# A change to a kernel

A Trainium2 kernel in raw Bass. Each change is traced through the code before it is run; then its result is given, and at the end why.

## The inputs

From the reference program:

~~~python
kernel_name = 'mk_gps_d1_gnn_r16_56a22f'
~~~

The reference program's inputs, by name, type and shape:

~~~text
x: float32 [3125, 256]
src: int32 [103125]
dst: int32 [103125]
edge_attr_5: float32 [103125, 5]
node_type_19: int32 [3125]
L0_gnn_Wk: float32 [19, 256, 192]
L0_gnn_bk: float32 [19, 192]
L0_gnn_Wq: float32 [19, 256, 192]
L0_gnn_bq: float32 [19, 192]
L0_gnn_Wv: float32 [19, 256, 192]
L0_gnn_bv: float32 [19, 192]
L0_gnn_Wa: float32 [19, 512, 256]
L0_gnn_ba: float32 [19, 256]
L0_gnn_gamma: float32 [19, 256]
L0_gnn_beta: float32 [19, 256]
L0_gnn_w_time: float32 [32]
L0_gnn_b_time: float32 [32]
L0_mix_wq: float32 [256, 256]
L0_mix_bq: float32 [256]
L0_mix_wk: float32 [256, 256]
L0_mix_bk: float32 [256]
L0_mix_wv: float32 [256, 256]
L0_mix_bv: float32 [256]
L0_mix_wo: float32 [256, 256]
L0_mix_bo: float32 [256]
L0_ffn_gate_w: float32 [256, 16]
L0_ffn_gate_b: float32 [16]
L0_ffn_w1: float32 [16, 256, 512]
L0_ffn_b1: float32 [16, 512]
L0_ffn_w2: float32 [16, 512, 256]
L0_ffn_b2: float32 [16, 256]
L0_ffn_gamma: float32 [256]
L0_ffn_beta: float32 [256]
~~~

## The kernel

This version passes the check below. Parts that the changes do not touch are left out, as marked.

~~~python
from contextlib import ExitStack, contextmanager
import numpy as np
import concourse.bass as bass
from concourse import mybir
F32 = mybir.dt.float32
BF16 = mybir.dt.bfloat16
I32 = mybir.dt.int32
ALU = mybir.AluOpType
ACT = mybir.ActivationFunctionType
AX = mybir.AxisListType
P = 128
N = 3125
D = 256
NB = (N + P - 1) // P
NP = NB * P
LAST = N - (NB - 1) * P
E = 103125
ET = (E + P - 1) // P
EP = ET * P
ELAST = E - (P - 1) * ET
TYPES = 19
TD = 32
PROJ = 192
HEADS = 4
DK = 56
VW = HEADS * DK
QKV = 2 * PROJ + DK
S = 4
ITEM = S * P
GUARD = ITEM
DIR_ROWS = EP + GUARD
# ... lines 32 to 38 stand in the diff
TABLE_ROWS = NP + P
BIG = 2.0 ** 100
MAGIC = 12582912.0
SCALE = 1.0 / float(np.sqrt(DK))
EPS = 1e-5
CHUNK = 13
EXPERTS = 16
FF = 512
MH = 8
MD = D // MH
class Chain:
    def __init__(self, eng, sem):
        self.eng, self.sem, self.n, self.term = eng, sem, 0, 0
    def __call__(self, ins):
        ins.then_inc(self.sem, 1)
        self.n += 1
        self.eng.wait_ge(self.sem, self.term + self.n)
    @contextmanager
    def loop(self, count, per):
        start = self.n
        with self.eng.Fori(0, count) as i:
            self.term = i * per
            yield i
            assert self.n - start == per, (self.n - start, per)
        self.n, self.term = start + per * count, 0
class Tick:
    def __init__(self, eng, sem, step, first, name):
        self.eng, self.sem, self.step = eng, sem, step
        self.reg = eng.alloc_register(name)
        eng.reg_mov(self.reg, first)
    def __call__(self, value=None):
        self.eng.wait_ge(self.sem, self.reg if value is None else value)
        self.eng.reg_add(self.reg, self.reg, self.step)
def bc(ap, axis, count):
    shape = list(ap.shape)
    shape.insert(axis, count)
    return ap.unsqueeze(axis).broadcast_to(shape)
def layer_norm(nc, link, act, src, sq, out, mean, var, std, s_var, s_std, turn):
    link(nc.vector.tensor_reduce(mean, src, AX.X, ALU.add))
    link(nc.vector.tensor_scalar(mean, mean, -1.0 / D, None, ALU.mult))
    link(nc.vector.tensor_tensor(out, src, bc(mean, 2, D), ALU.add))
    link(nc.vector.tensor_tensor(sq, out, out, ALU.mult))
    nc.vector.tensor_reduce(var, sq, AX.X, ALU.add).then_inc(s_var, 1)
    link.eng.wait_ge(s_std, turn)
    link(nc.vector.reciprocal(std, std))
    link(nc.vector.tensor_tensor(out, out, bc(std, 2, D), ALU.mult))
def build(nc, a, out):
    with ExitStack() as whole:
        def keep(name, shape, dt=F32):
            return whole.enter_context(nc.sbuf_tensor(name, shape, dt))
        rec_d = nc.dram_tensor("records", [DIRS * DIR_ROWS, REC], F32, kind="Internal").ap()
# ... lines 90 to 92 left out
        consts = keep("consts", [P, 4])
        ident = keep("ident", [P, P])
        identb = keep("identb", [P, P], BF16)
        iota = keep("iota", [P, P])
        types = keep("types", [P, NP])
        xn = keep("xn", [P, NB, D])
        with ExitStack() as edges:
            def hold(name, shape, dt=F32):
                return edges.enter_context(nc.sbuf_tensor(name, shape, dt))
            qtab = hold("qtab", [P, NB, DK])
            item_blk = hold("item_blk", [P, NI], I32)
            item_qblk = hold("item_qblk", [P, NI], I32)
            item_row = hold("item_row", [P, NI], I32)
            item_base = hold("item_base", [P, NI])
            prepare(nc, a, rec_d, kv_d, mix_d, consts, ident, identb, iota, qtab,
                    item_blk, item_qblk, item_row, item_base, types, xn)
            messages(nc, a, rec_d, kv_d, agg_d, consts, ident, identb, iota, qtab,
                     item_blk, item_qblk, item_row, item_base)
        finish(nc, a, agg_d, mix_d, consts, ident, types, xn, out)
def prepare(nc, a, rec_d, kv_d, mix_d, consts, ident, identb, iota, qtab,
            item_blk, item_qblk, item_row, item_base, types, xn):
    with ExitStack() as ctx:
        def sb(name, shape, dt=F32):
            return ctx.enter_context(nc.sbuf_tensor(name, shape, dt))
        def ps(name, shape, dt=F32):
            return ctx.enter_context(nc.psum_tensor(name, shape, dt))
        def sem(name):
            return ctx.enter_context(nc.semaphore(name))
        work = sb("work", [P, 2, ET])
        ends_i = work[:, :, :].bitcast(I32)
# ... lines 123 to 125 left out
        mask = sb("mask", [P, ET], I32)
        scan, rank = work[:, 0, :], work[:, 1, :]
        pos = sb("pos", [P, 2, ET], I32)
# ... lines 129 to 132 left out
        small = sb("small", [P, 8, SLOTS])
        small_i = sb("small_i", [P, SLOTS], I32)
        items = work[:, :, :].rearrange("p a t -> p (a t)")[:, 0:3 * NI].rearrange("p (a n) -> p a n", a=3)
        item_n = sb("item_n", [P, NI])
        item_ni = sb("item_ni", [P, NI], I32)
        before = sb("before", [P, P])
        ones = sb("ones", [P, P])
        stage = [sb(f"stage{i}", [P, CHUNK, REC]) for i in range(2)]
        spos = [sb(f"spos{i}", [P, CHUNK], I32) for i in range(2)]
        guard = sb("guard", [P, S, REC])
# ... lines 143 to 145 left out
        WK = sb("WK", [P, 2, TYPES, QKV])
        wq_raw = sb("wq_raw", [P, TYPES, PROJ])
        types_i = xnT[:, 0, :].bitcast(I32)
        attr = wq_raw[:, :, :].rearrange("p a b -> p (a b)")
        bias = sb("bias", [TYPES, QKV])
# ... lines 151 to 153 left out
        pidx_i = sb("pidx_i", [P, 1], I32)
        iota_i = sb("iota_i", [P, P], I32)
# ... lines 156 to 158 left out
        def carve(shape, rows=P):
            size = int(np.prod(shape))
            lo, place[0] = place[0], place[0] + size
            v = WK[:, :, :, :].rearrange("p a b c -> p (a b c)")[0:rows, lo:lo + size]
            names = "abc"[:len(shape)]
            return v.rearrange(f"p ({' '.join(names)}) -> p {' '.join(names)}", **dict(zip(names, shape)))
# ... lines 165 to 190 left out
        s_w = sem("s_w")
# ... lines 192 to 236 left out
        def _(sp):
# ... lines 238 to 250 left out
            for kc in range(2):
                sp.dma_start(WK[:, kc, :, 0:PROJ], a["L0_gnn_Wk"][:, kc * P:kc * P + P, :].rearrange("t i o -> i t o")).then_inc(s_w, 16)
                sp.dma_start(WK[:, kc, :, PROJ:2 * PROJ], a["L0_gnn_Wv"][:, kc * P:kc * P + P, :].rearrange("t i o -> i t o")).then_inc(s_w, 16)
            sp.dma_start(bias[:, 0:PROJ], a["L0_gnn_bk"]).then_inc(s_w, 16)
            sp.dma_start(bias[:, PROJ:2 * PROJ], a["L0_gnn_bv"]).then_inc(s_w, 16)
            sp.dma_start(bq_raw[:, :], a["L0_gnn_bq"]).then_inc(s_w, 16)
# ... lines 257 to 274 left out
        def _(pool):
# ... lines 276 to 282 left out
            nc.gpsimd.iota(iota_i[:, :], pattern=[[1, P]], base=0, channel_multiplier=0).then_inc(s_iota, 1)
            nc.gpsimd.iota(pidx_i[:, :], pattern=[[0, 1]], base=0, channel_multiplier=1).then_inc(s_iota, 1)
            nc.gpsimd.iota(item_ni[:, :], pattern=[[1, NI]], base=0, channel_multiplier=0).then_inc(s_iota, 1)
# ... lines 286 to 292 left out
            for d in range(DIRS):
                pool.wait_ge(s_pos, d + 1)
                centre, other = (1, 0) if d == 0 else (0, 1)
                cols = [(0, ends[:, centre, :]), (1, ends[:, other, :]), (2, logs[:, 1 + d, :]),
                        (3, logs[:, 2 - d, :]), (4, logs[:, 0, :])]
                def fill(u, c, first):
                    if not first:
                        nscat[u]()
                    for n, v in cols:
                        nc.gpsimd.tensor_copy(stage[u][:, :, n], v[:, bass.ds(c * CHUNK, CHUNK)]).then_inc(s_copied, 1)
                    nc.gpsimd.tensor_copy(spos[u][:, :], pos[:, d, bass.ds(c * CHUNK, CHUNK)]).then_inc(s_copied, 1)
# ... lines 304 to 317 left out
        def _(act):
# ... lines 319 to 321 left out
            nc.scalar.activation(logs[:, :, :], at[:, 0:3, :], ACT.Ln, bias=1.0).then_inc(s_log, 1)
            act.wait_ge(s_var, 1)
            nc.scalar.activation(stat[:, 2, :], stat[:, 1, :], ACT.Sqrt, bias=consts[:, 0:1], scale=1.0 / D).then_inc(s_std, 1)
            turned = Tick(act, s_psT, 1, 1, "turned")
            with act.Fori(0, NB) as b:
                turned()
                nc.scalar.copy(xnT[:, :, bass.ds(b * P, P)], psT).then_inc(s_xT, 1)
            act.wait_ge(s_gout, 48)
            with act.Fori(0, NB) as b:
# ... lines 331 to 340 left out
                nc.scalar.copy(qtab[:, bass.ds(b, 1), TD:DK], psK[:, 2 * PROJ:2 * PROJ + lo].unsqueeze(1)).then_inc(s_kvrow, 1)
                act.wait_ge(s_kvrow, b + 1)
                act.dma_start(kv_d[bass.ds(b * P, P), :], kv_row[:, :]).then_inc(s_kvout, 16)
            act.wait_ge(s_kvout, NB * 16)
            with act.Fori(0, NB) as b:
                act.wait_ge(s_kz, b + 1)
                nc.scalar.activation(fk[:, 1, 0:D], fk[:, 0, 0:D], ACT.Exp).then_inc(s_kexp, 1)
            with act.Fori(0, NB) as b:
                act.wait_ge(s_qz, b + 1)
                nc.scalar.activation(fk[:, 1, 0:D], fk[:, 0, 0:D], ACT.Exp).then_inc(s_qexp, 1)
# ... lines 351 to 356 left out
                act.dma_start(mix_d[bass.ds(b * P, P), :], mrow[:, :]).then_inc(s_mout, 16)
            act.wait_ge(s_mout, NB * 16)
        @block.vector
        def _(dve):
# ... lines 361 to 365 left out
            nc.vector.memset(xnT[:, 0, :].bitcast(I32), -1).then_inc(s_clear, 1)
# ... lines 367 to 370 left out
            nc.vector.memset(consts[:, 3:4], 1.0).then_inc(s_clear, 1)
# ... lines 372 to 378 left out
            for d in range(DIRS):
                centre = 1 - d
# ... lines 381 to 383 left out
                for k in range(KB):
                    link(nc.vector.tensor_scalar(mask[:, :], key[:, :], float(k), None, ALU.is_equal))
                    link(nc.vector.tensor_tensor_scan(scan, mask[:, :], mask[:, :], 0.0, ALU.add, ALU.max))
                    last = nc.vector.tensor_copy(tot[:, d, k:k + 1], scan[:, ET - 1:ET])
                    if k == KB - 1:
                        last.then_inc(s_tot, 1)
# ... lines 390 to 424 left out
            link(nc.vector.tensor_scalar(items[:, 1, :], items[:, 1, :], float(SLOTS - 1), None, ALU.min))
# ... lines 426 to 428 left out
            nc.vector.tensor_copy(item_blk[:, :], items[:, 1, :])
            nc.vector.tensor_copy(item_qblk[:, :], items[:, 2, :])
            link(nc.vector.tensor_scalar(item_base[:, :], items[:, 2, :], float(P), None, ALU.mult))
# ... lines 432 to 436 left out
            with dve.Fori(0, NB) as b:
                dve.wait_ge(s_psT, b)
                nc.vector.tensor_copy(xs[:, :], xn[:, bass.ds(b, 1), :].rearrange("p b d -> p (b d)")).then_inc(s_xs, 1)
            def head_sum(dst, src):
                link(nc.vector.tensor_tensor(dst, src[..., 0:DK], src[..., DK:2 * DK], ALU.add))
                link(nc.vector.tensor_tensor(dst, dst, src[..., 2 * DK:3 * DK], ALU.add))
                link(nc.vector.tensor_tensor(dst[..., 0:PROJ - 3 * DK], dst[..., 0:PROJ - 3 * DK], src[..., 3 * DK:PROJ], ALU.add))
# ... lines 444 to 447 left out
            dve.wait_ge(s_w, 16 * 7)
            head_sum(bias[:, 2 * PROJ:QKV], bq_raw[:, :])
            nc.vector.memset(rn[:, :], 0.0).then_inc(s_wsum, 1)
            dve.wait_ge(s_xT, NB)
            with dve.Fori(0, NB) as b:
                cols = bass.ds(b * P, P)
                dve.wait_ge(s_mm, b * TYPES)
                nc.vector.tensor_scalar(one_t[:, :], types[0:TYPES, cols], pidx[0:TYPES, :], None, ALU.is_equal).then_inc(s_mask, 1)
                for t in range(TYPES):
                    dve.wait_ge(s_mm, b * TYPES + max(t - 2, 0))
                    nc.vector.scalar_tensor_tensor(xm[t % 3][:, :, :], bc(types[:, cols], 1, 2), float(t), xnT[:, :, cols],
                                                   ALU.is_equal, ALU.mult).then_inc(s_mask, 1)
# ... lines 460 to 463 left out
            with link.loop(NB, 1) as b:
# ... lines 465 to 472 left out
            for c in range(2):
                for h in range(4):
                    r = slice(h * MD, h * MD + MD)
                    nc.vector.tensor_copy(kvm[r, c, h * MD:h * MD + MD], psV[c][r, c * P + h * MD:c * P + h * MD + MD])
                    last = nc.vector.tensor_copy(kvm[r, c, P + h:P + h + 1], psV[c][r, D:D + 1])
            last.then_inc(s_kvm, 1)
            with link.loop(NB, 4) as b:
                dve.wait_ge(s_qps, b + 1)
                link(nc.vector.tensor_tensor(fk[:, 0, D:2 * D].rearrange("p (c n) -> p c n", c=2), psQ, bc(mb[:, :], 2, P), ALU.add))
# ... lines 482 to 490 left out
                nc.vector.tensor_tensor(mo[:, :].rearrange("p (h d) -> p h d", h=MH), psO[:, 0, 0:D].rearrange("p (h d) -> p h d", h=MH),
                                        bc(rn[:, :], 2, MD), ALU.mult).then_inc(s_mo, 1)
        @block.tensor
        def _(pe):
# ... lines 495 to 500 left out
            with pe.Fori(0, NB) as b:
# ... lines 502 to 507 left out
            with pe.Fori(0, NB) as b:
                pe.wait_ge(s_mask, b * (TYPES + 1) + 1)
                pe.wait_ge(s_kvrow, b)
                nc.tensor.matmul(psK[:, 0:QKV], one_t[:, :], bias[:, :], start=True, stop=False)
                for t in range(TYPES):
                    pe.wait_ge(s_mask, b * (TYPES + 1) + t + 2)
                    nc.tensor.matmul(psK[:, 0:QKV], xm[t % 3][:, 0, :], WK[:, 0, t, :], start=False, stop=False)
                    mm = nc.tensor.matmul(psK[:, 0:QKV], xm[t % 3][:, 1, :], WK[:, 1, t, :], start=False, stop=t == TYPES - 1)
                    mm.then_inc(s_mm, 1)
            pe.wait_ge(s_mw, 16 * 8)
            for b in range(NB):
# ... lines 519 to 522 left out
                for n in range(2):
                    for c in range(2):
                        nc.tensor.matmul(psM[:, n, :], xnT[:, c, cols], mw[:, 1 + n, c, :], start=c == 0, stop=False)
                    mm = nc.tensor.matmul(psM[:, n, :], ones[0:1, :], mbr[:, n, :], start=False, stop=True)
                mm.then_inc(s_kzps, 1)
                pe.wait_ge(s_vf, b + 1)
                for c in range(2):
                    mm = nc.tensor.matmul(psV[c][:, 0:D + 1], kf[0:rows, c * P:c * P + P], vf[0:rows, :], start=b == 0, stop=b == NB - 1)
                mm.then_inc(s_kf, 1)
            pe.wait_ge(s_kvm, 1)
            with pe.Fori(0, NB) as b:
                cols = bass.ds(b * P, P)
                for m in range(2):
                    for c in range(2):
                        mm = nc.tensor.matmul(psQ[:, m, :], mw[:, 0, c, m * P:m * P + P], xnT[:, c, cols], start=c == 0, stop=c == 1)
                mm.then_inc(s_qps, 1)
                pe.wait_ge(s_qT, b + 1)
                pe.wait_ge(s_mo, b)
                for c in range(2):
                    nc.tensor.matmul(psO[:, 0, c * P:c * P + P], qT[:, c, :], kvm[:, c, 0:P], start=True, stop=True)
                    mm = nc.tensor.matmul(psM[:, 1, c * 4:c * 4 + 4], qT[:, c, :], kvm[:, c, P:P + 4], start=True, stop=True)
                mm.then_inc(s_ops, 1)
                pe.wait_ge(s_mo, b + 1)
                pe.wait_ge(s_moTs, b)
                nc.tensor.transpose(psT[:, 0, :], mo[:, 0:P], ident[:, :])
                nc.tensor.transpose(psT[:, 1, :], mo[:, P:D], ident[:, :]).then_inc(s_moT, 1)
                pe.wait_ge(s_moTs, b + 1)
                pe.wait_ge(s_mrow, b)
                for c in range(2):
                    nc.tensor.matmul(psO[:, 1, 0:D], moT[:, c, :], mw[:, 3, c, :], start=c == 0, stop=False)
                nc.tensor.matmul(psO[:, 1, 0:D], ones[0:1, :], mbr[:, 2, :], start=False, stop=True).then_inc(s_mops, 1)
# ... lines 554 to 587 stand in the diff
def messages(nc, a, rec_d, kv_d, agg_d, consts, ident, identb, iota, qtab,
             item_blk, item_qblk, item_row, item_base):
    with ExitStack() as ctx:
        def sb(name, shape, dt=F32):
            return ctx.enter_context(nc.sbuf_tensor(name, shape, dt))
        def ps(name, shape, dt=F32):
# ... lines 594 to 619 stand in the diff
        z = sb("z", [P, S, HEADS])
# ... lines 621 to 627 stand in the diff
        wt = sb("wt", [P, 2, TD])
        den = sb("den", [P, SLOTS, HEADS])
        psOT = ps("psOT", [P, 2 * S, P], BF16)[:, 0:S, :]
        psX = ps("psX", [PARTS * HEADS, 2 * S, P], BF16)[:, 0:S, :]
# ... lines 632 to 644 stand in the diff
        s_fr = sem("s_fr")
        s_sin = sem("s_sin")
        s_oh = sem("s_oh")
        s_noh = sem("s_noh")
        s_ot = sem("s_ot")
        s_oht = sem("s_oht")
        s_qg = sem("s_qg")
        s_att = sem("s_att")
        s_x = sem("s_x2")
        s_attT = sem("s_attT")
        s_b = [sem(f"s_b{h}") for h in range(HEADS)]
        s_m = sem("s_m")
        s_alpha = sem("s_alpha")
        s_mg = sem("s_mg")
        s_z = sem("s_z")
        s_w = sem("s_w2")
        s_pay = sem("s_pay")
        s_agg = sem("s_agg")
        s_acc = sem("s_acc")
        s_sum = sem("s_sum")
        s_out = sem("s_out2")
        block = ctx.enter_context(nc.Block())
        @block.sync
        def _(sp):
            sp.dma_start(wt[:, 0, :], a["L0_gnn_w_time"].rearrange("(o n) -> o n", o=1).broadcast_to([P, TD])).then_inc(s_wt, 16)
            sp.dma_start(wt[:, 1, :], a["L0_gnn_b_time"].rearrange("(o n) -> o n", o=1).broadcast_to([P, TD])).then_inc(s_wt, 16)
            def load(it):
# ... lines 672 to 680 stand in the diff
            sp.wait_ge(s_sum, 2)
            sp.dma_start(agg_d.rearrange("(b p) d -> p b d", p=P), acc[:, 0:NB, 0:D]).then_inc(s_out, 16)
# ... lines 683 to 695 stand in the diff
                for j in range(S):
                    pool.indirect_dma_start(out=kv[u][:, j, TD:TD + 2 * PROJ], out_offset=None, in_=kv_d,
# ... lines 698 to 704 stand in the diff
                nc.gpsimd.tensor_tensor(ph[u][:, :, :, :].rearrange("p s e d -> p (s e) d"), ph[u][:, :, :, :].rearrange("p s e d -> p (s e) d"),
                                        bc(wt[:, 1, :], 1, 3 * S), ALU.add).then_inc(s_ph, 1)
            each_item(pool, gather)
# ... lines 708 to 750 stand in the diff
            link(nc.vector.tensor_reduce(selc[:, :], ident[0:PARTS * HEADS, 0:PARTS * HEADS].rearrange("k (a h) -> k h a", a=PARTS), AX.X, ALU.add))
            nc.vector.tensor_copy(sel[:, :, :], bc(selc[:, :], 2, P))
            dve.wait_ge(s_wt, 32)
            turn = float(1 / (2 * np.pi))
# ... lines 755 to 770 stand in the diff
                    link(nc.vector.tensor_reduce(red[:, :, :], prod[:, :, :, :], AX.X, ALU.add))
                    nc.vector.tensor_scalar(att[u][:, :, 0:3], red[:, :, 1:4], SCALE, None, ALU.mult)
                    link(nc.vector.tensor_scalar(att[u][:, :, 3:4], red[:, :, 0:1], SCALE, None, ALU.mult))
                    hi, mid, lo = (parts[u][:, :, k * HEADS:(k + 1) * HEADS] for k in range(PARTS))
                    link(nc.vector.tensor_copy(hi, att[u][:, :, :]))
# ... lines 776 to 800 stand in the diff
                    link(nc.vector.tensor_tensor(mnew[u][:, :], m, top[:, :], ALU.max))
# ... lines 802 to 816 stand in the diff
            heads = acc[:, :, 0:PAYW].rearrange("p b (h d) -> p b h d", h=HEADS)
            link(nc.vector.tensor_scalar(den[:, :, :], heads[:, :, :, 0], 1e-16, None, ALU.add))
            link(nc.vector.reciprocal(den[:, :, :], den[:, :, :]))
            link(nc.vector.tensor_tensor(heads[:, :, :, 1:DK + 1], heads[:, :, :, 1:DK + 1], bc(den[:, :, :], 3, DK), ALU.mult))
            link(nc.vector.tensor_tensor(heads[:, 0:NB, :, 1:DK + 1], heads[:, 0:NB, :, 1:DK + 1], heads[:, NB:SLOTS, :, 1:DK + 1], ALU.add))
            link(nc.vector.tensor_tensor(acc[:, 0:NB, PAYW:ACCW], acc[:, 0:NB, PAYW:ACCW], acc[:, NB:SLOTS, PAYW:ACCW], ALU.add))
            for h in range(HEADS):
                link(nc.vector.tensor_copy(acc[:, NB:SLOTS, h * DK:h * DK + DK], heads[:, 0:NB, h, 1:DK + 1]))
            link(nc.vector.tensor_copy(acc[:, NB:SLOTS, VW:D], acc[:, 0:NB, PAYW:ACCW]))
# ... lines 826 to 832 stand in the diff
                    wait(pe, s_attT, it.n)
# ... lines 834 to 872 stand in the diff
    with ExitStack() as ctx:
        def sb(name, shape, dt=F32):
            return ctx.enter_context(nc.sbuf_tensor(name, shape, dt))
        def ps(name, shape, dt=F32):
            return ctx.enter_context(nc.psum_tensor(name, shape, dt))
        def sem(name):
            return ctx.enter_context(nc.semaphore(name))
        BC = 5
        HALF = BC * P // 2
        CH = NB // BC
        FC = FF // P
        x1 = sb("x1", [P, NB, D])
        mix = sb("mix", [P, NB, D])
        WA = sb("WA", [P, 2, TYPES, D])
        raw = sb("raw", [P, TYPES, D])
        agg = [sb(f"agg{i}", [P, D]) for i in range(2)]
        aggT = sb("aggT", [P, 2, P])
        xm = [sb(f"fm{i}", [P, 2, P]) for i in range(3)]
        rows = sb("rows", [TYPES, 3, D])
        one_t = sb("one_t2", [TYPES, P])
        pidx = sb("pidx2", [P, 1])
        pidx_i = sb("pidx2_i", [P, 1], I32)
        y = sb("y", [P, D])
        bn = sb("bn", [P, 6])
# ... lines 897 to 907 left out
        ex_i = sb("ex_i", [P, EXPERTS], I32)
# ... lines 909 to 926 left out
        s_agg = [sem(f"s_agg_f{i}") for i in range(2)]
# ... lines 928 to 931 left out
        def _(sp):
# ... lines 933 to 950 left out
            def load_agg(i, b, used):
                sp.lower_val(b * P * D * 4)
                wait(sp, q["s_aggT"], used)
                sp.dma_start(agg[i][:, :], agg_d[bass.ds(b * P, P), :]).then_inc(s_agg[i], 16)
            load_agg(0, 0, 0)
            with sp.Fori(0, NB // 2) as b:
                load_agg(1, b * 2 + 1, b * 2)
                load_agg(0, b * 2 + 2, b * 2 + 1)
            def load_expert(i, e):
                sp.dma_start(w1[i][:, :, :], a["L0_ffn_w1"][bass.ds(e, 1), :, :].rearrange("o (c p) f -> p (o c) f", p=P)).then_inc(s_ww[i], 16)
                sp.dma_start(w2[i][:, :, :], a["L0_ffn_w2"][bass.ds(e, 1), :, :].rearrange("o (c p) f -> p (o c) f", p=P)).then_inc(s_ww[i], 16)
            load_expert(0, 0)
            load_expert(1, 1)
            with sp.Fori(0, EXPERTS // 2 - 1) as g:
                for i in range(2):
                    e = g * 2 + (2 + i)
                    sp.lower_val(e * D * FF * 4)
# ... lines 968 to 974 left out
        def _(pool):
            nc.gpsimd.iota(pidx_i[:, :], pattern=[[0, 1]], base=0, channel_multiplier=1).then_inc(q["s_iota"], 1)
            nc.gpsimd.iota(ex_i[:, :], pattern=[[1, EXPERTS]], base=0, channel_multiplier=0).then_inc(q["s_iota"], 1)
        @block.scalar
        def _(act):
            with act.Fori(0, NB) as b:
# ... lines 981 to 984 left out
                nc.scalar.activation(std1[:, :], mv[:, 1:2], ACT.Sqrt, bias=consts[:, 0:1]).then_inc(q["s_std"], 1)
            act.wait_ge(q["s_var"], NB + 1)
            nc.scalar.activation(stat[:, 2, :], stat[:, 1, :], ACT.Sqrt, bias=consts[:, 0:1], scale=1.0 / D).then_inc(q["s_std"], 1)
            turned = Tick(act, q["s_tT"], 1, 1, "turned2")
            with act.Fori(0, NB) as b:
                turned()
                nc.scalar.copy(x2T[:, :, bass.ds(b * P, P)], psT).then_inc(q["s_tTs"], 1)
            act.wait_ge(q["s_g"], 1)
            nc.scalar.activation(gs[:, 3, :], gs[:, 2, :], ACT.Exp).then_inc(q["s_g"], 1)
            with act.Fori(0, NB) as b:
                act.wait_ge(q["s_gT"], b + 1)
                nc.scalar.copy(GT[:, :], psY[0:EXPERTS, 0:P]).then_inc(q["s_gTs"], 1)
            hidden = Tick(act, q["s_h"], 1, 1, "hidden")
            with act.Fori(0, EXPERTS // 2) as g:
                for k in range(2 * CH):
                    n = g * (2 * CH) + k
                    for m in range(FC * 2):
                        hidden()
                        nc.scalar.activation(h[k % 2][:, m // 2, m % 2, :], psH[m % 4][:, 0:HALF], ACT.Relu,
                                             bias=b1[:, bass.ds(g * 2 + k // CH, 1), m // 2]).then_inc(q["s_hs"], 1)
            act.wait_ge(q["s_var"], NB + 2)
            nc.scalar.activation(stat[:, 2, :], stat[:, 1, :], ACT.Sqrt, bias=consts[:, 0:1], scale=1.0 / D).then_inc(q["s_std"], 1)
        @block.vector
        def _(dve):
# ... lines 1009 to 1022 left out
            with link.loop(NB, 5) as b:
                cols = bass.ds(b * P, P)
                dve.wait_ge(q["s_mm"], b * TYPES)
                nc.vector.tensor_scalar(one_t[:, :], types[0:TYPES, cols], pidx[0:TYPES, :], None, ALU.is_equal).then_inc(q["s_mask"], 1)
                dve.wait_ge(q["s_aggTs"], b + 1)
                for t in range(TYPES):
                    dve.wait_ge(q["s_mm"], b * TYPES + max(t - 2, 0))
                    nc.vector.scalar_tensor_tensor(xm[t % 3][:, :, :], bc(types[:, cols], 1, 2), float(t), aggT[:, :, :],
                                                   ALU.is_equal, ALU.mult).then_inc(q["s_mask"], 1)
# ... lines 1032 to 1046 left out
            with dve.Fori(0, NB) as b:
                dve.wait_ge(q["s_tT"], b)
                nc.vector.tensor_copy(y[:, :], xn[:, bass.ds(b, 1), :].rearrange("p b d -> p (b d)")).then_inc(q["s_stage"], 1)
# ... lines 1050 to 1062 left out
            nc.vector.tensor_tensor(gs[:, 2, :], gs[:, 4, :], gs[:, 0, :], ALU.subtract).then_inc(q["s_g"], 1)
# ... lines 1064 to 1070 left out
            with link.loop(NB, 1) as b:
                dve.wait_ge(q["s_gT"], b)
                nc.vector.tensor_copy(t1[:, 0, :], G[:, bass.ds(b, 1), :].rearrange("p b e -> p (b e)")).then_inc(q["s_stage"], 1)
# ... lines 1074 to 1077 left out
            with dve.Fori(0, EXPERTS // 2) as g:
                for k in range(2 * CH):
                    n = g * (2 * CH) + k
                    for b in range(BC):
                        m = k * BC + b
                        blk = (k % CH) * BC + b
                        dve.wait_ge(q["s_es"], n * BC + b)
                        dve.wait_ge(q["s_e"], n * BC + b + 1)
                        nc.vector.scalar_tensor_tensor(mix[:, blk, :], psE[m % 2][:, 0:D], G[:, blk, bass.ds(g * 2 + k // CH, 1)],
                                                       mix[:, blk, :], ALU.mult, ALU.add).then_inc(q["s_es"], 1)
# ... lines 1088 to 1094 left out
        def _(pe):
            pe.wait_ge(q["s_wsum"], 2)
            pe.wait_ge(q["s_rows"], 48)
            def project(i, b, turn):
                pe.wait_ge(s_agg[i], turn)
# ... lines 1100 to 1121 left out
            for b in range(NB):
# ... lines 1123 to 1125 left out
                mm = nc.tensor.matmul(o, ones1[:, :], gb[:, :], start=False, stop=True)
            mm.then_inc(q["s_lg"], 1)
# ... lines 1128 to 1135 left out
            with pe.Fori(0, EXPERTS // 2) as g:
                for k in range(2 * CH):
# ... lines 1138 to 1141 left out
                    for m in range(FC * 2):
# ... lines 1143 to 1145 left out
                        for kc in range(2):
                            mm = nc.tensor.matmul(psH[m % 4][:, 0:HALF], w1[i][:, kc, f * P:f * P + P], x2T[:, kc, lo:lo + HALF], start=kc == 0, stop=kc == 1)
                        mm.then_inc(q["s_h"], 1)
                    pe.wait_ge(q["s_hs"], n * (FC * 2) + FC * 2)
                    for b in range(BC):
# ... lines 1151 to 1153 left out
                        for f in range(FC):
                            mm = nc.tensor.matmul(psE[m % 2][:, 0:D], rows_h[:, f, b * P:b * P + P], w2[i][:, f, :], start=f == 0, stop=f == FC - 1)
                        mm.then_inc(q["s_e"], 1)
# ... lines 1157 to 1176 left out
~~~

## The check

Each version is built for the chip and then run in the instruction-level simulator with its race detector on. The run must end, and the outputs must be finite and agree with the reference within bounds. A version can fail by a data race, a semaphore race, a deadlock, NaN or inf, wrong values, a read of memory that it has not written, or a refusal by the build. The simulator fills memory that was never written with NaN and refuses most reads of bytes that still belong to an earlier tile.

## Change 1, to the kernel above

~~~diff
--- before.py
+++ after.py
@@ -32,7 +32,8 @@
 DIRS = 2
 REC = 5
 NI = E // ITEM * DIRS + NB * DIRS
-NI += (2 - NI) % 3
+BUFS = 4
+NI += (5 - NI) % BUFS
 SLOTS = NB * DIRS
 PAYW = HEADS * (DK + 1)
 ACCW = PAYW + TD
@@ -554,34 +555,32 @@
 class Item:
     def __init__(self, c, i=None):
         self.c, self.i = c, i
-        self.u = c % 3
+        self.u = c % BUFS
         self.n = self.count()
-        self.j = c // 3 if i is None else i + c // 3
+        self.j = c // BUFS if i is None else i + c // BUFS
     def exists(self):
         return self.i is not None or 0 <= self.c < NI
     def count(self, plus=0, times=1, gap=0):
         const = (self.c + plus) * times - gap
-        return const if self.i is None else self.i * (3 * times) + const
+        return const if self.i is None else self.i * (BUFS * times) + const
 def each_item(eng, body):
-    for n in range(3):
+    for n in range(BUFS):
         body(Item(n))
-    with eng.Fori(0, NI // 3 - 1) as i:
-        for u in range(3):
-            body(Item(3 + u, i))
-    for n in range(NI // 3 * 3, NI):
+    with eng.Fori(0, NI // BUFS - 1) as i:
+        for u in range(BUFS):
+            body(Item(BUFS + u, i))
+    for n in range(NI // BUFS * BUFS, NI):
         body(Item(n))
 def each_step(eng, body, link=None, per=0):
-    def step(s):
-        body(Item(s - 1), Item(s), Item(s + 1))
-    step(-1)
-    step(0)
-    count = (NI - 2) // 3
-    loop = link.loop(count, 3 * per) if link else eng.Fori(0, count)
+    for s in range(-2, 3):
+        body(*(Item(s + k) for k in range(-2, 3)))
+    count = (NI - 5) // BUFS
+    loop = link.loop(count, BUFS * per) if link else eng.Fori(0, count)
     with loop as i:
-        for k in range(3):
-            body(*(Item(k + m, i) for m in range(3)))
-    step(NI - 1)
-    step(NI)
+        for m in range(BUFS):
+            body(*(Item(3 + m + k, i) for k in range(-2, 3)))
+    for s in range(NI - 2, NI + 2):
+        body(*(Item(s + k) for k in range(-2, 3)))
 def wait(eng, sem, value):
     if not isinstance(value, int) or value > 0:
         eng.wait_ge(sem, value)
@@ -594,26 +593,26 @@
             return ctx.enter_context(nc.psum_tensor(name, shape, dt))
         def sem(name):
             return ctx.enter_context(nc.semaphore(name))
-        def three(name, shape, dt=F32):
-            return [sb(f"{name}{u}", shape, dt) for u in range(3)]
+        def four(name, shape, dt=F32):
+            return [sb(f"{name}{u}", shape, dt) for u in range(BUFS)]
         ROW = TD + 2 * PROJ + TD
         acc = sb("acc", [P, SLOTS, ACCW])
         mstate = sb("mstate", [P, SLOTS, HEADS])
-        rec = three("rec", [P, S, REC])
-        idx = three("idx", [P, S], I32)
-        kv = three("kv", [P, S, ROW])
-        ph = three("ph", [P, S, 3, TD])
-        fr = three("fr", [P, S, 3, TD])
-        oh = three("oh", [P, S, P])
-        noh = three("noh", [P, S, P], BF16)
-        oht = three("oht", [P, S, P])
-        eq = three("eq", [P, S, DK])
-        pay = three("pay", [P, S, ACCW])
-        att = three("att", [P, S, HEADS])
-        mnew = three("mnew", [P, HEADS])
-        dm = three("dm", [P, HEADS])
-        alpha = three("alpha", [P, HEADS])
-        centre = sb("centre", [P, S])
+        rec = four("rec", [P, S, REC])
+        idx = four("idx", [P, S], I32)
+        kv = four("kv", [P, S, ROW])
+        ph = four("ph", [P, S, 3, TD])
+        fr = four("fr", [P, S, 3, TD])
+        oh = four("oh", [P, S, P])
+        noh = four("noh", [P, S, P], BF16)
+        oht = four("oht", [P, S, P])
+        eq = [sb(f"eq{u}", [P, S, DK]) for u in range(2)]
+        pay = four("pay", [P, S, ACCW])
+        att = four("att", [P, S, HEADS])
+        mnew = four("mnew", [P, HEADS])
+        dm = four("dm", [P, HEADS])
+        alpha = four("alpha", [P, HEADS])
+        centre = four("centre", [P, S])
         qs = sb("qs", [P, S, DK])
         prod = sb("prod", [P, S, HEADS, DK])
         red = sb("red", [P, S, HEADS])
@@ -621,7 +620,7 @@
         top = sb("top", [P, HEADS])
         PARTS = 3
         rest = sb("rest", [P, S, HEADS])
-        parts = three("parts", [P, S, PARTS * HEADS], BF16)
+        parts = four("parts", [P, S, PARTS * HEADS], BF16)
         attT = sb("attT", [PARTS * HEADS, S, P], BF16)
         selc = sb("selc", [PARTS * HEADS, HEADS])
         sel = sb("sel", [PARTS * HEADS, HEADS, P], BF16)
@@ -632,13 +631,13 @@
         psB = [ps(f"psB{h}", [P, S, P]) for h in range(HEADS)]
         psG = ps("psG", [P, 512])
         psA = ps("psA", [P, 512])
-        qg = psG[:, 0:S * DK].rearrange("p (s d) -> p s d", s=S)
-        mg = psG[:, S * DK:S * (DK + HEADS)].rearrange("p (s h) -> p s h", s=S)
+        qg = [psG[:, u * S * DK:(u + 1) * S * DK].rearrange("p (s d) -> p s d", s=S) for u in range(2)]
+        mg = psG[:, 2 * S * DK:S * (2 * DK + HEADS)].rearrange("p (s h) -> p s h", s=S)
         s_wt = sem("s_wt")
         s_set = sem("s_set")
         s_dve = sem("s_dve2")
-        s_rec = [sem(f"s_rec{u}") for u in range(3)]
-        s_kv = [sem(f"s_kv{u}") for u in range(3)]
+        s_rec = [sem(f"s_rec{u}") for u in range(BUFS)]
+        s_kv = [sem(f"s_kv{u}") for u in range(BUFS)]
         s_idx = sem("s_idx")
         s_ph = sem("s_ph")
         s_whole = sem("s_whole")
@@ -672,9 +671,9 @@
                 row = sp.value_load(item_row[0:1, bass.ds(it.n, 1)], min_val=0, max_val=DIRS * DIR_ROWS - ITEM)
                 sp.lower_val(row * REC * 4)
                 if it.i is not None:
-                    sp.lower_val(it.count(-2, 2))
-                wait(sp, s_oh, it.count(-2))
-                wait(sp, s_ph, it.count(-2, 2))
+                    sp.lower_val(it.count(-3, 2))
+                wait(sp, s_oh, it.count(-3))
+                wait(sp, s_ph, it.count(-3, 2))
                 sp.dma_start(rec[it.u][:, :, :].rearrange("p s c -> p (s c)"),
                              rec_d[bass.ds(row, ITEM), :].rearrange("(p s) c -> p (s c)", p=P)).then_inc(s_rec[it.u], 16)
             each_item(sp, load)
@@ -683,13 +682,13 @@
             sp.wait_ge(s_out, 16)
         @block.gpsimd
         def _(pool):
-            have_rec = [Tick(pool, s_rec[u], 16, 16, f"have_rec{u}") for u in range(3)]
+            have_rec = [Tick(pool, s_rec[u], 16, 16, f"have_rec{u}") for u in range(BUFS)]
             have_idx = Tick(pool, s_idx, 1, 1, "have_idx")
             kv_free = Tick(pool, s_pay, 1, 1, "kv_free")
             def gather(it):
                 u = it.u
-                if it.i is not None or it.c >= 3:
-                    kv_free(it.count(-2) if it.i is None else None)
+                if it.i is not None or it.c >= BUFS:
+                    kv_free(it.count(-3) if it.i is None else None)
                 have_rec[u](it.j * 16 + 16 if it.i is None else None)
                 nc.gpsimd.tensor_copy(idx[u][:, :], rec[u][:, :, 1]).then_inc(s_idx, 1)
                 have_idx(it.c + 1 if it.i is None else None)
@@ -698,7 +697,7 @@
                                             in_offset=bass.IndirectOffsetOnAxis(ap=idx[u][:, j:j + 1], axis=0)).then_inc(s_kv[u], 16)
                 if it.i is None and it.c == 0:
                     pool.wait_ge(s_set, 1)
-                wait(pool, s_fr, it.count(-2))
+                wait(pool, s_fr, it.count(-3))
                 nc.gpsimd.tensor_tensor(ph[u][:, :, :, :], bc(rec[u][:, :, 2:5], 3, TD),
                                         bc(bc(wt[:, 0, :], 1, 3), 1, S), ALU.mult).then_inc(s_ph, 1)
                 pool.wait_ge(s_ph, it.count(1, 2, 1))
@@ -708,43 +707,47 @@
         @block.scalar
         def _(act):
             act.wait_ge(s_set, 1)
-            def step(last, it, nxt):
-                if last.exists():
-                    u = last.u
-                    act.wait_ge(s_z, last.n + 1)
+            def step(old, last, it, nxt, far):
+                if old.exists():
+                    u = old.u
+                    act.wait_ge(s_z, old.n + 1)
                     nc.scalar.activation(pay[u][:, :, 0:PAYW].rearrange("p s (h d) -> p s h d", h=HEADS)[:, :, :, 0],
                                          z[:, :, :], ACT.Exp).then_inc(s_w, 1)
+                    act.wait_ge(s_m, old.n + 1)
+                    nc.scalar.activation(alpha[u][:, :], dm[u][:, :], ACT.Exp).then_inc(s_alpha, 1)
+                if nxt.exists():
+                    u = nxt.u
+                    act.wait_ge(s_ot, nxt.n + 1)
+                    wait(act, s_mg, nxt.count(-3))
+                    nc.scalar.activation(oht[u][:, :, :], psOT, ACT.Identity, bias=1.0, scale=1.0 / BIG).then_inc(s_oht, 1)
+                if far.exists():
+                    act.wait_ge(s_ph, far.n * 2 + 2)
+                    nc.scalar.activation(fr[far.u][:, :, :, :], ph[far.u][:, :, :, :], ACT.Identity, bias=consts[:, 1:2]).then_inc(s_whole, 1)
+                if nxt.exists():
+                    u = nxt.u
+                    act.wait_ge(s_fr, nxt.n + 1)
+                    wait(act, s_pay, nxt.count(-3))
+                    wait(act, s_agg, nxt.count(-3))
+                    turn = -6.283185
+                    kv_ends = kv[u][:, :, :]
+                    nc.scalar.activation(kv_ends[:, :, 0:TD], fr[u][:, :, 0, :], ACT.Sin, scale=turn).then_inc(s_sin, 1)
+                    nc.scalar.activation(kv_ends[:, :, ROW - TD:ROW], fr[u][:, :, 0, :], ACT.Sin, scale=turn).then_inc(s_sin, 1)
+                    nc.scalar.activation(eq[u % 2][:, :, 0:TD], fr[u][:, :, 1, :], ACT.Sin, scale=turn).then_inc(s_sin, 1)
+                    nc.scalar.activation(pay[u][:, :, PAYW:ACCW], fr[u][:, :, 2, :], ACT.Sin, scale=turn).then_inc(s_sin, 1)
                 if it.exists():
                     act.wait_ge(s_x, it.n + 1)
                     wait(act, s_b[HEADS - 1], it.n)
                     nc.scalar.copy(attT[:, :, :], psX).then_inc(s_attT, 1)
-                if nxt.exists():
-                    u = nxt.u
-                    act.wait_ge(s_ph, nxt.n * 2 + 2)
-                    nc.scalar.activation(fr[u][:, :, :, :], ph[u][:, :, :, :], ACT.Identity, bias=consts[:, 1:2]).then_inc(s_whole, 1)
-                    act.wait_ge(s_oh, nxt.n + 1)
-                    wait(act, s_b[HEADS - 1], nxt.count(-2))
+                if far.exists():
+                    u = far.u
+                    act.wait_ge(s_oh, far.n + 1)
+                    wait(act, s_b[HEADS - 1], far.count(-3))
                     nc.scalar.activation(noh[u][:, :, :], oh[u][:, :, :], ACT.Identity, bias=consts[:, 2:3], scale=BIG).then_inc(s_noh, 1)
-                    act.wait_ge(s_ot, nxt.n + 1)
-                    wait(act, s_mg, nxt.count(-2))
-                    nc.scalar.activation(oht[u][:, :, :], psOT, ACT.Identity, bias=1.0, scale=1.0 / BIG).then_inc(s_oht, 1)
-                    act.wait_ge(s_fr, nxt.n + 1)
-                    wait(act, s_pay, nxt.count(-2))
-                    wait(act, s_agg, nxt.count(-2))
-                    turn = -6.283185
-                    kv_ends = kv[u][:, :, :]
-                    nc.scalar.activation(kv_ends[:, :, 0:TD], fr[u][:, :, 0, :], ACT.Sin, scale=turn).then_inc(s_sin, 1)
-                    nc.scalar.activation(kv_ends[:, :, ROW - TD:ROW], fr[u][:, :, 0, :], ACT.Sin, scale=turn).then_inc(s_sin, 1)
-                    nc.scalar.activation(eq[u][:, :, 0:TD], fr[u][:, :, 1, :], ACT.Sin, scale=turn).then_inc(s_sin, 1)
-                    nc.scalar.activation(pay[u][:, :, PAYW:ACCW], fr[u][:, :, 2, :], ACT.Sin, scale=turn).then_inc(s_sin, 1)
-                if it.exists():
-                    act.wait_ge(s_m, it.n + 1)
-                    nc.scalar.activation(alpha[it.u][:, :], dm[it.u][:, :], ACT.Exp).then_inc(s_alpha, 1)
             each_step(act, step)
         @block.vector
         def _(dve):
             link = Chain(dve, s_dve)
-            for u in range(3):
+            for u in range(2):
                 nc.vector.memset(eq[u][:, :, TD:DK], 0.0)
             nc.vector.memset(mstate[:, :, :], -BIG)
             nc.vector.memset(acc[:, :, :], 0.0)
@@ -755,16 +758,16 @@
             link(nc.vector.tensor_scalar(wt[:, 0, :], wt[:, 0, :], turn, None, ALU.mult))
             link(nc.vector.tensor_scalar(wt[:, 1, :], wt[:, 1, :], turn, 0.25, ALU.mult, ALU.add))
             nc.vector.memset(top[:, :], 0.0).then_inc(s_set, 1)
-            def step(last, it, nxt):
-                if last.exists():
-                    dve.wait_ge(s_mg, last.n + 1)
-                    link(nc.vector.tensor_tensor(z[:, :, :], att[last.u][:, :, :], mg, ALU.subtract))
+            def step(old, last, it, nxt, far):
+                if old.exists():
+                    dve.wait_ge(s_mg, old.n + 1)
+                    link(nc.vector.tensor_tensor(z[:, :, :], att[old.u][:, :, :], mg, ALU.subtract))
                     nc.vector.tensor_scalar(z[:, :, :], z[:, :, :], 0.0, None, ALU.min).then_inc(s_z, 1)
                 if it.exists():
                     u = it.u
                     dve.wait_ge(s_qg, it.n + 1)
                     dve.wait_ge(s_sin, it.n * 4 + 4)
-                    link(nc.vector.tensor_tensor(qs[:, :, :], qg, eq[u][:, :, :], ALU.add))
+                    link(nc.vector.tensor_tensor(qs[:, :, :], qg[u % 2], eq[u % 2][:, :, :], ALU.add))
                     dve.wait_ge(s_kv[u], it.j * 64 + 64)
                     link(nc.vector.tensor_tensor(prod[:, :, :, :], kv[u][:, :, 0:VW].rearrange("p s (h d) -> p s h d", h=HEADS),
                                                  bc(qs[:, :, :], 2, HEADS), ALU.mult))
@@ -776,25 +779,17 @@
                     link(nc.vector.tensor_tensor(rest[:, :, :], att[u][:, :, :], hi, ALU.subtract))
                     link(nc.vector.tensor_copy(mid, rest[:, :, :]))
                     nc.vector.tensor_tensor(lo, rest[:, :, :], mid, ALU.subtract).then_inc(s_att, 1)
-                if last.exists():
-                    u = last.u
-                    dve.wait_ge(s_w, last.n + 1)
+                if old.exists():
+                    u = old.u
+                    dve.wait_ge(s_w, old.n + 1)
                     rows = pay[u][:, :, 0:PAYW].rearrange("p s (h d) -> p s h d", h=HEADS)
                     nc.vector.tensor_tensor(rows[:, :, :, 1:DK + 1], kv[u][:, :, VW:2 * VW].rearrange("p s (h d) -> p s h d", h=HEADS),
                                             rows[:, :, :, 0:1].broadcast_to([P, S, HEADS, DK]), ALU.mult).then_inc(s_pay, 1)
-                if nxt.exists():
-                    u = nxt.u
-                    dve.wait_ge(s_rec[u], nxt.j * 16 + 16)
-                    link(nc.vector.tensor_scalar(centre[:, :], rec[u][:, :, 0], item_base[:, bass.ds(nxt.n, 1)], None, ALU.subtract))
-                    wait(dve, s_agg, nxt.count(-2))
-                    nc.vector.tensor_tensor(oh[u][:, :, :], bc(iota[:, :], 1, S), bc(centre[:, :], 2, P), ALU.is_equal).then_inc(s_oh, 1)
-                    dve.wait_ge(s_whole, nxt.n + 1)
-                    nc.vector.scalar_tensor_tensor(fr[u][:, :, :, :], fr[u][:, :, :, :], -MAGIC, ph[u][:, :, :, :], ALU.add, ALU.subtract).then_inc(s_fr, 1)
-                if it.exists():
-                    u = it.u
-                    slot = dve.value_load(item_blk[0:1, bass.ds(it.n, 1)], min_val=0, max_val=SLOTS - 1)
+                if last.exists():
+                    u = last.u
+                    slot = dve.value_load(item_blk[0:1, bass.ds(last.n, 1)], min_val=0, max_val=SLOTS - 1)
                     for h in range(HEADS):
-                        dve.wait_ge(s_b[h], it.n + 1)
+                        dve.wait_ge(s_b[h], last.n + 1)
                         ins = nc.vector.tensor_reduce(top[:, h:h + 1], psB[h][:, :, :].rearrange("p s n -> p (s n)"), AX.X, ALU.max)
                     link(ins)
                     m = mstate[:, bass.ds(slot, 1), :].rearrange("p b h -> p (b h)")
@@ -802,15 +797,23 @@
                     link(nc.vector.tensor_tensor(dm[u][:, :], m, mnew[u][:, :], ALU.subtract))
                     link(nc.vector.tensor_tensor(m, m, top[:, :], ALU.max))
                     nc.vector.tensor_scalar(top[:, :], top[:, :], 0.0, None, ALU.mult).then_inc(s_m, 1)
-                if last.exists():
-                    u = last.u
-                    slot = dve.value_load(item_blk[0:1, bass.ds(last.n, 1)], min_val=0, max_val=SLOTS - 1)
-                    dve.wait_ge(s_alpha, last.n + 1)
-                    wait(dve, s_acc, last.n)
+                if far.exists():
+                    u = far.u
+                    dve.wait_ge(s_rec[u], far.j * 16 + 16)
+                    link(nc.vector.tensor_scalar(centre[u][:, :], rec[u][:, :, 0], item_base[:, bass.ds(far.n, 1)], None, ALU.subtract))
+                    wait(dve, s_agg, far.count(-3))
+                    nc.vector.tensor_tensor(oh[u][:, :, :], bc(iota[:, :], 1, S), bc(centre[u][:, :], 2, P), ALU.is_equal).then_inc(s_oh, 1)
+                    dve.wait_ge(s_whole, far.n + 1)
+                    nc.vector.scalar_tensor_tensor(fr[u][:, :, :, :], fr[u][:, :, :, :], -MAGIC, ph[u][:, :, :, :], ALU.add, ALU.subtract).then_inc(s_fr, 1)
+                if old.exists():
+                    u = old.u
+                    slot = dve.value_load(item_blk[0:1, bass.ds(old.n, 1)], min_val=0, max_val=SLOTS - 1)
+                    dve.wait_ge(s_alpha, old.n + 1)
+                    wait(dve, s_acc, old.n)
                     row = acc[:, bass.ds(slot, 1), :].rearrange("p b w -> p (b w)")
                     heads = row[:, 0:PAYW].rearrange("p (h d) -> p h d", h=HEADS)
                     link(nc.vector.tensor_tensor(heads, heads, bc(alpha[u][:, :], 2, DK + 1), ALU.mult))
-                    dve.wait_ge(s_agg, last.n + 1)
+                    dve.wait_ge(s_agg, old.n + 1)
                     nc.vector.tensor_tensor(row, row, psA[:, 0:ACCW], ALU.add).then_inc(s_acc, 1)
             each_step(dve, step, link, 14)
             dve.wait_ge(s_acc, NI)
@@ -826,7 +829,25 @@
             nc.vector.tensor_copy(acc[:, 0:NB, 0:D], acc[:, NB:SLOTS, 0:D]).then_inc(s_sum, 2)
         @block.tensor
         def _(pe):
-            def step(last, it, nxt):
+            def step(old, last, it, nxt, far):
+                if last.exists():
+                    u = last.u
+                    pe.wait_ge(s_attT, last.n + 1)
+                    pe.wait_ge(s_noh, last.n + 1)
+                    wait(pe, s_m, last.n)
+                    for h in range(HEADS):
+                        nc.tensor.matmul(psB[h][:, :, :], sel[:, h, :], attT[:, :, :], start=True, stop=False)
+                        for j in range(S):
+                            mm = nc.tensor.matmul(psB[h][:, j, :], noh[u][:, j, :], identb[:, :], start=False, stop=j == S - 1)
+                        mm.then_inc(s_b[h], 1)
+                if nxt.exists():
+                    u = nxt.u
+                    blk = pe.value_load(item_qblk[0:1, bass.ds(nxt.n, 1)], min_val=0, max_val=NB - 1)
+                    pe.wait_ge(s_oht, nxt.n + 1)
+                    wait(pe, s_att, nxt.count(-1))
+                    for j in range(S):
+                        mm = nc.tensor.matmul(qg[u % 2][:, j, :], oht[u][:, j, :], qtab[:, bass.ds(blk, 1), :].rearrange("p b d -> p (b d)"), start=True, stop=True)
+                    mm.then_inc(s_qg, 1)
                 if it.exists():
                     u = it.u
                     pe.wait_ge(s_att, it.n + 1)
@@ -834,39 +855,26 @@
                     for j in range(S):
                         mm = nc.tensor.transpose(psX[:, j, :], parts[u][:, j, :], identb[:, :])
                     mm.then_inc(s_x, 1)
-                    pe.wait_ge(s_attT, it.n + 1)
-                    pe.wait_ge(s_noh, it.n + 1)
-                    wait(pe, s_m, it.n)
-                    for h in range(HEADS):
-                        nc.tensor.matmul(psB[h][:, :, :], sel[:, h, :], attT[:, :, :], start=True, stop=False)
-                        for j in range(S):
-                            mm = nc.tensor.matmul(psB[h][:, j, :], noh[u][:, j, :], identb[:, :], start=False, stop=j == S - 1)
-                        mm.then_inc(s_b[h], 1)
-                if last.exists():
-                    u = last.u
-                    pe.wait_ge(s_pay, last.n + 1)
-                    wait(pe, s_acc, last.n)
+                if old.exists():
+                    u = old.u
+                    pe.wait_ge(s_pay, old.n + 1)
+                    wait(pe, s_acc, old.n)
                     for j in range(S):
                         mm = nc.tensor.matmul(psA[:, 0:ACCW], oh[u][:, j, :], pay[u][:, j, :], start=j == 0, stop=j == S - 1)
                     mm.then_inc(s_agg, 1)
-                if nxt.exists():
-                    u = nxt.u
-                    pe.wait_ge(s_noh, nxt.n + 1)
-                    wait(pe, s_oht, nxt.n)
+                if last.exists():
+                    u = last.u
+                    pe.wait_ge(s_m, last.n + 1)
+                    for j in range(S):
+                        mm = nc.tensor.matmul(mg[:, j, :], oht[u][:, j, :], mnew[u][:, :], start=True, stop=True)
+                    mm.then_inc(s_mg, 1)
+                if far.exists():
+                    u = far.u
+                    pe.wait_ge(s_noh, far.n + 1)
+                    wait(pe, s_oht, far.n)
                     for j in range(S):
                         mm = nc.tensor.transpose(psOT[:, j, :], noh[u][:, j, :], identb[:, :])
                     mm.then_inc(s_ot, 1)
-                    blk = pe.value_load(item_qblk[0:1, bass.ds(nxt.n, 1)], min_val=0, max_val=NB - 1)
-                    pe.wait_ge(s_oht, nxt.n + 1)
-                    for j in range(S):
-                        mm = nc.tensor.matmul(qg[:, j, :], oht[u][:, j, :], qtab[:, bass.ds(blk, 1), :].rearrange("p b d -> p (b d)"), start=True, stop=True)
-                    mm.then_inc(s_qg, 1)
-                if it.exists():
-                    u = it.u
-                    pe.wait_ge(s_m, it.n + 1)
-                    for j in range(S):
-                        mm = nc.tensor.matmul(mg[:, j, :], oht[u][:, j, :], mnew[u][:, :], start=True, stop=True)
-                    mm.then_inc(s_mg, 1)
             pe.wait_ge(s_set, 1)
             each_step(pe, step)
 def finish(nc, a, agg_d, mix_d, consts, ident, types, xn, out):
~~~

### Trace

1. The hunks, in order.
- Constants: `BUFS = 4`, new padding of `NI`.
- `Item`, `each_item`, `each_step`: modulus 4, five items per step (`old, last, it, nxt, far`).
- SBUF: `four(...)` buffers, `eq` cut to two, `centre` fourfold, `parts` fourfold.
- PSUM: `qg` becomes two slices of `psG`, `mg` moves up in `psG`; four `s_rec`, four `s_kv`.
- SP `load` and Pool `gather`: reuse waits go from `count(-2)` to `count(-3)`.
- ACT step reordered: `pay`, `alpha`, `oht`, `fr`, Sin writes, `attT`, `noh`.
- DVE step reordered: `z`, `qs`, `pay`, `top`, `oh`, `acc`.
- PE step reordered: `psB`, `qg`, `psX`, `psA`, `mg`, `psOT`.

2. Counts. `E // ITEM` = 201, so `NI` = 402 + 50 = 452; `(5 - 452) % 4` = 1, `NI` = 453. `each_step`: steps -2..2 static, `count` = 448 // 4 = 112, loop centres `3 + m + 4i` = 3..450, tail `range(451, 455)`. Every item 0..452 takes all five roles once. In the loop `c` runs 1..8, never negative; `far` peaks at 452. `j = i + c // 4` equals `n // 4`. `each_item`: 0..3 static, 112 trips for 4..451, then 452. The `items` view needs 3 × 453 = 1359 of 2 × 806 = 1612 floats, which fits.

3. `link` count per step: `old` 1, `it` 7, `last` 4 (`link(ins)`, `mnew`, `dm`, `m`), `far` 1, `old` 1: 14, matching `each_step(dve, step, link, 14)`; the assertion sees 56 per trip.

4. Space. One buffer set per partition: `kv` 7168, `ph` 1536, `fr` 1536, `oh` 2048, `noh` 1024, `oht` 2048, `pay` 4160, small ones about 320 bytes: about 19.8 KB added, less one `eq` of 896. Totals: four sets 79.4 KB, `acc` 52000, `xn` 25600, `types` 12800, `qtab` 5600, item tables 7248, `prod` 3584, the rest under 10 KB: about 196 KB against about 208 KiB (212992 bytes). It fits. PSUM still has eight tensors. `mg` spans columns 448..463 of 512.

5. Reuse waits. Item n reuses the buffer of n-4, whose completion is count n-3. SP waits `s_oh >= n-3` (after the linked `centre` read of `rec`) and `s_ph >= 2(n-3)`. Pool `kv_free` ticks from 1 at item 4, which is 4-3; item 452 waits for 449. `s_pay` n-3 covers both DVE reads of `kv[u]`. `ph[u]` is rewritten after `s_fr >= n-3`, which follows `s_whole`. `fr[far.u]` was last read by Sin on ACT itself three steps earlier; the `s_z` wait at step s (n = s+2) follows DVE's `s_sin` wait for item s-1, so those reads are complete.

6. Deadlock question, step s. DVE order: needs `s_mg` of item s-2 (PE step s-1), `s_qg` of s (PE step s-1), `s_w` (ACT step s, needing `s_z` from the top of DVE step s), `s_b` of s-1 (first block of PE step s), `s_whole` of s+2 (ACT step s), `s_agg` of s-2 (PE step s, needing `s_pay` already issued). PE `nxt` needs `s_oht` of s+1: ACT step s, after `s_z`, `s_m` of s-2 (DVE step s-1) and `s_ot` (PE step s-1). ACT `attT` needs `s_x` of PE step s, which needs `s_att` of DVE step s; DVE needs nothing late from ACT step s before it. ACT `noh` needs `s_oh` from DVE `far`, which follows `s_b` only. PE's final transpose needs that `noh`. Pool for item s+2 needs `s_pay` of s-2, issued before DVE's `far` block. No cycle forms.

7. `eq[u % 2]`: ACT writes it for item s+1 at step s; the earlier reader is DVE's `qs` for item s-1 at step s-1. ACT step s first waits `s_z >= s-1`, raised at the start of DVE step s, after the linked `qs` add. For s = 1, `old` is missing, but `act.wait_ge(s_fr, 3)` is raised in DVE step 0 after its `it` block. Ordered.

8. Bank `psG` now holds `qg[0]` (columns 0..223), `qg[1]` (224..447) and `mg` (448..463), one 2 KiB bank on all four quadrants. The question: can PE write it while DVE reads it? In the passing code the `qg` matmuls came after the `it` block's `pe.wait_ge(s_att, it.n + 1)`, so DVE's reads of `mg` and `qg` at the top of its step had finished. That wait now sits behind the `qg` matmuls.

9. Step s on PE before `nc.tensor.matmul(qg[u % 2][:, j, :], ...)` for item s+1:
- `s_attT >= s`: ACT step s-1.
- `wait(pe, s_m, last.n)`: `s_m >= s-1`, DVE step s-1.
- `pe.wait_ge(s_oht, nxt.n + 1)`: ACT step s, which follows `s_z` of DVE step s; the `mg` read is therefore complete.
- `wait(pe, s_att, nxt.count(-1))`: `s_att >= s`, meaning item s-1, the earlier reader of the same slice.
DVE step s then runs `link(nc.vector.tensor_tensor(qs[:, :, :], qg[u % 2], eq[u % 2][:, :, :], ALU.add))` on slice s % 2. Its completion shows to PE first as `s_att >= s+1`, which PE waits for after the `qg` matmuls. DVE's own waits are `s_qg >= s+1` (PE step s-1) and `s_sin`. No semaphore orders that read against the write of slice (s+1) % 2.

10. Numbers, s = 0. DVE: waits `s_qg >= 1`, `s_sin >= 4`, reads columns 0..223. PE step 0: `last` missing; waits `s_oht >= 2`; `count(-1)` = 0 skips the `s_att` wait; writes columns 224..447. ACT step -1 raises `s_sin` to 4, then writes `noh` of item 1; PE transposes it, ACT step 0 raises `s_oht` to 2. That chain passes through no DVE step 0 instruction: `s_oh >= 2` comes from DVE step -1. The read and the write are unordered. At s = 100, PE waits `s_oht >= 102`, `s_att >= 100` and writes `qg[1]` while DVE reads `qg[0]` for item 100; both start just after `s_z`. The last such pair is s = 451. The Trainium skill, "PSUM — Partial Sum Buffer", states that a TensorE write and a VectorE read in one bank and quadrant collide even on disjoint columns, and that PSUM is to be guarded by bank. This is a bank conflict.

11. Remaining places. `mg` matmuls wait `s_m >= s`, raised in DVE step s after its `mg` and `qg` reads. DVE's `mg` read at step s+1 follows `s_mg`; the later transposes go to `psOT`. `psB` is rewritten after `s_m`, and `psA` after `s_acc`. `psOT` waits `s_oht >= far.n`, `psX` waits `s_attT >= it.n`. `z` is rewritten after DVE's `s_w` wait of the previous step. `dm[u]` of item n+4 is written at DVE step n+5, after the `s_alpha` wait at step n+2. All `qg` and `mg` matmuls are single `start=True, stop=True` groups, so cleared written-bits lose nothing. The order of `mstate` updates and of `alpha` scaling stays by item.

12. Weighing. Counts, space, buffer reuse and progress all close. One pair stays open: PE's write of `qg[(s+1) % 2]` against DVE's read of `qg[s % 2]` in bank `psG`, unordered from step 0 onward on every step. The bytes are disjoint, so the fault depends on being judged by bank. The forecast is a data race of the PSUM bank-conflict kind.

Verdict before the run: it fails with a data race (chance of passing: 22 in 100).

### Result

The version failed with a data race.

~~~text
PsumBankConflict: PSUM bank conflict (core 0): PE WRITE(psG) and the earlier DVE READ(psG) both use PSUM bank 6, partitions 0-31, and nothing orders them: the earlier instruction is DVE instruction #1420 and engine PE is only synchronized with DVE instructions through #1418.
Prior Instruction I-2989 : DVE TensorTensor wait:S[s_sin]>=4 out=[dt.float32@qs_set:[[224, 128], [1, 224]]] in=[dt.float32@psG_set:[[512, 128], [1, 224]], dt.float32@eq0_set:[[224, 128], [1, 224]]] op=AluOpType.add  update:S[s_dve2]++1
Current Instruction I-4001 :  PE Matmult out=[dt.float32@psG_set+224:[[512, 128], [1, 56]]] in=[dt.float32@qtab_set:R[PE_tmp_3999][[1400, 128], [1, 56]], dt.float32@oht1_set:[[512, 128], [1, 128]]] start_tensor_calc=True stop_tensor_calc=True tile_size=(128, 128) tile_position=(0, 0) 
~~~

## Trying a fix

Steps 9 and 10 found it: I-2989 is DVE's `qs` read of `psG` columns 0 to 223, I-4001 PE's write at column 224, both in bank 6. PE must wait for `s_att >= nxt.n`; no spare bank remains for a second `qg` tensor.

~~~diff
--- before.py
+++ after.py
@@ -845,5 +845,5 @@
                     blk = pe.value_load(item_qblk[0:1, bass.ds(nxt.n, 1)], min_val=0, max_val=NB - 1)
                     pe.wait_ge(s_oht, nxt.n + 1)
-                    wait(pe, s_att, nxt.count(-1))
+                    wait(pe, s_att, nxt.n)
                     for j in range(S):
                         mm = nc.tensor.matmul(qg[u % 2][:, j, :], oht[u][:, j, :], qtab[:, bass.ds(blk, 1), :].rearrange("p b d -> p (b d)"), start=True, stop=True)
~~~

For item 1, PE now waits for `s_att >= 1`, raised after the linked `qs` read of item 0; every later pair closes likewise. The `mg` matmuls already follow `s_m`. DVE reaches that `s_att` with `s_qg` from PE's previous step and before it waits for `s_b`, so no cycle appears. Counts and space stay unchanged. A hidden conflict elsewhere is the remaining risk, a small one since the other reuse waits close. Chance of passing: 88 in 100.

The patched version passed the check.

The pass confirms the cause; the patched version was not run on a chip. The patch cures the fault: the matmuls for item s+1 now follow the `qs` add of item s. It gives up their overlap with DVE's whole `it` block, up to `parts`, though only the `qs` read needed ordering. The code shows that this wait leaves the second `qg` slice without use; one slice would do.

## Why change 1 failed

The deciding rule is in the message and in the Trainium skill, "PSUM — Partial Sum Buffer": PSUM is guarded by bank and quadrant, not by address. Before the change, `pe.wait_ge(s_att, it.n + 1)` stood ahead of the `qg` matmuls and protected them. On a chip an overlap raises a collision error and can corrupt the read (not run).

The trace in hindsight. The forecast before the change was run was right. Steps 8 to 10 decided it, and they hold.

Step 7 holds: at s = 1, `nxt` is item 2, and count 3 of `s_fr` is raised in DVE step 0 after its `it` block. Step 6 has one false clause: `s_oh` in DVE's `far` block does not follow `s_b` only. It also follows `dve.wait_ge(s_rec[u], far.j * 16 + 16)` and `wait(dve, s_agg, far.count(-3))`, which is `s_agg >= s-1`, raised by the `psA` matmuls of PE step s. Those matmuls come before PE's final transpose and do not wait for that `noh`, so the conclusion that no cycle forms still stands.

Step 11's `s_attT >= it.n` for `psX` rests on a printed line. The failing run settles the doubt of step 12: the check judges by bank, not by bytes. The patched version passed with both slices kept, so the missing order was the fault that the check reported, not the column layout by itself.

To carry over. When a PSUM result is double-buffered as two column slices of one bank, check that each matmul is also ordered, directly or through other waits, against the other engine's read of the other slice on the same partitions; a wait on the previous reader of the same slice does not by itself keep the bank free.
